# A change to a kernel

A Trainium2 kernel in raw Bass. Each change is traced through the code before it is run; then its result is given, and at the end why.

## The inputs

From the reference program:

~~~python
kernel_name = 'mk_flamingo_gated_d1_seqx_r8_b203c1'
~~~

The reference program's inputs, by name, type and shape:

~~~text
x: float32 [8, 128, 256]
ctx_2048: float32 [8, 128, 256]
g_xattn: float32 [1]
g_ffn: float32 [1]
L0_ffn_w1: float32 [1024, 256]
L0_ffn_b1: float32 [1024]
L0_ffn_w2: float32 [256, 1024]
L0_ffn_b2: float32 [256]
~~~

## The kernel

This version passes the check below.

~~~python
from contextlib import ExitStack
import concourse.bass as bass
from concourse import mybir
F32 = mybir.dt.float32
F32R = mybir.dt.float32r
BF16 = mybir.dt.bfloat16
ALU = mybir.AluOpType
ACT = mybir.ActivationFunctionType
P = 128
def flamingo_gated_block(
    nc: bass.Bass,
    x: bass.AP,
    ctx_kv: bass.AP,
    g_xattn: bass.AP,
    g_ffn: bass.AP,
    w1: bass.AP,
    b1: bass.AP,
    w2: bass.AP,
    b2: bass.AP,
    out: bass.AP,
):
    B, D, N = x.shape
    F = w1.shape[0]
    NC = N // P
    FC = F // P
    TOKENS = B * D
    PAIRS = B // 2
    GROUP = 512
    NG = TOKENS // GROUP
    BPG = GROUP // D
    HALF_W = FC // 2
    SM_SCALE = float(D) ** -0.5
    LN_EPS = 1e-5
    QUANT_EPS = 1e-8
    HALF_MEAN = 0.5 / (F * N)
    assert D == P and N == 2 * P and F % (2 * P) == 0 and TOKENS % GROUP == 0
    with ExitStack() as stack:
        def sb(name, shape, dt=F32):
            return stack.enter_context(nc.sbuf_tensor(name, shape, dt))
        def sem(name):
            return stack.enter_context(nc.semaphore(name))
        x_sb = sb("x_sb", [P, B, N])
        c_sb = sb("c_sb", [P, B, N])
        w1_sb = sb("w1_sb", [P, FC, N])
        w2_sb = sb("w2_sb", [P, NC, F])
        b1_sb = sb("b1_sb", [P, FC])
        b2_sb = sb("b2_sb", [P, N])
        gates = sb("gates", [P, 2])
        ident = sb("ident", [P, P])
        ident16 = sb("ident16", [P, P], BF16)
        ones = sb("ones", [P, P])
        neg_half = sb("neg_half", [P, B])
        stats1 = sb("stats1", [P, B, 6])
        mv1 = sb("mv1", [P, B, 2])
        var1 = sb("var1", [P, B])
        rstd1 = sb("rstd1", [P, B])
        q_sb = sb("q_sb", [P, B, N])
        ctxT = sb("ctxT", [P, B, NC, P])
        PR = 3
        probs = sb("probs", [P, PR, NC, N])
        tg = sb("tg", [P, 2])
        x1 = sb("x1", [P, B, N])
        stats2 = sb("stats2", [P, B, 6])
        mv2 = sb("mv2", [P, B, 2])
        var2 = sb("var2", [P, B])
        rstd2 = sb("rstd2", [P, B])
        z_sb = sb("z_sb", [P, B, N])
        zT_hi = sb("zT_hi", [P, NC, TOKENS], F32R)
        zT_lo = sb("zT_lo", [P, NC, TOKENS], F32R)
        w_abs = sb("w_abs", [P, F * N // P], BF16)
        row_abs = sb("row_abs", [P, 2, 2])
        thr = sb("thr", [P, 2])
        neg_thr = sb("neg_thr", [P, 2])
        below = sb("below", [P, F * N // P], BF16)
        t1 = sb("t1", [P, FC, N], BF16)
        t2 = sb("t2", [P, NC, F], BF16)
        w1T = sb("w1T", [P, NC, FC, P], F32R)
        w2T = sb("w2T", [P, FC, N], F32R)
        GR = 3
        act = sb("act", [P, GR, GROUP])
        act_hi = sb("act_hi", [P, NG, FC, GROUP], F32R)
        act_lo = sb("act_lo", [P, NG, FC, GROUP], F32R)
        b2g = sb("b2g", [P, N])
        x1b = sb("x1b", [P, B, N])
        out_sb = q_sb
        banks = [stack.enter_context(nc.psum_tensor(f"bank{i}", [P, 512], F32)) for i in range(8)]
        score_ps = [banks[0], banks[1]]
        pv_ps = [banks[2], banks[3]]
        tr_ps = [banks[4], banks[5]]
        z_ps = [banks[6], banks[7], banks[6], banks[4]]
        mean_ps = banks[7]
        wt_ps = [banks[4], banks[5], banks[5], banks[4]]
        h_ps = [banks[0], banks[1], banks[6], banks[7]]
        NH = len(h_ps)
        o_ps = [banks[2], banks[3]]
        x_loads = [(0, 1), (1, 2), (2, 4), (4, 8)]
        load_of = [next(i for i, (a, b) in enumerate(x_loads) if a <= n < b) for n in range(B)]
        x_in = [sem(f"x_in{i}") for i in range(len(x_loads))]
        c_in = [sem(f"c_in{i}") for i in range(len(x_loads))]
        w1_in, w2_in = sem("w1_in"), sem("w2_in")
        g1_in, g2_in, b1_in, b2_in = sem("g1_in"), sem("g2_in"), sem("b1_in"), sem("b2_in")
        ident_zero, ident_one, ident_ready, const_ready = (
            sem("ident_zero"), sem("ident_one"), sem("ident_ready"), sem("const_ready"))
        stats1_done, mv1_done, var1_done, rstd1_done, q_done = (
            sem("stats1_done"), sem("mv1_done"), sem("var1_done"), sem("rstd1_done"), sem("q_done"))
        ctx_tr, ctxT_done = sem("ctx_tr"), sem("ctxT_done")
        scores_done, probs_done, pv_done = sem("scores_done"), sem("probs_done"), sem("pv_done")
        tg_done, x1_done = sem("tg_done"), sem("x1_done")
        stats2_done, mv2_done, var2_done, rstd2_done, z_done = (
            sem("stats2_done"), sem("mv2_done"), sem("var2_done"), sem("rstd2_done"), sem("z_done"))
        z_tr, zhi_done, zlo_done = sem("z_tr"), sem("zhi_done"), sem("zlo_done")
        abs_done, mean_done, thr_done = sem("abs_done"), sem("mean_done"), sem("thr_done")
        below_done, below2_done, tern_done = sem("below_done"), sem("below2_done"), sem("tern_done")
        h_free, hi2_done = sem("h_free"), sem("hi2_done")
        w_tr, wT_done = sem("w_tr"), sem("wT_done")
        h_done, act_done, hi_done, lo_done = sem("h_done"), sem("act_done"), sem("hi_done"), sem("lo_done")
        b2g_done, x1b_done, o_done, out_done, stored = (
            sem("b2g_done"), sem("x1b_done"), sem("o_done"), sem("out_done"), sem("stored"))
        x_dram = x.rearrange("b d n -> d b n")
        c_dram = ctx_kv.rearrange("b d n -> d b n")
        out_dram = out.rearrange("b d n -> d b n")
        w1_dram = w1.rearrange("(p j) n -> p j n", j=FC)
        b1_dram = b1.rearrange("(p j) -> p j", j=FC)
        w2_dram = w2.rearrange("(c p) f -> p c f", p=P)
        WCOLS = F * N // P
        BELOW_PART = WCOLS // 8
        w1_flat = w1_sb[:, :, :].rearrange("p j n -> p (j n)")
        w2_flat = w2_sb[:, :, :].rearrange("p c f -> p (c f)")
        t1_flat = t1[:, :, :].rearrange("p j n -> p (j n)")
        t2_flat = t2[:, :, :].rearrange("p c f -> p (c f)")
        HI_ON_VECTOR = [u for u in range(FC) if u % 2 == 0]
        hi_count = [sum(v not in HI_ON_VECTOR for v in range(u + 1)) for u in range(NG * FC)]
        block = stack.enter_context(nc.Block())
        @block.sync
        def _(sp):
            def load_batches(i):
                a, b = x_loads[i]
                sp.dma_start(x_sb[:, a:b, :], x_dram[:, a:b, :]).then_inc(x_in[i], 16)
                sp.dma_start(c_sb[:, a:b, :], c_dram[:, a:b, :]).then_inc(c_in[i], 16)
            load_batches(0)
            load_batches(1)
            load_batches(2)
            sp.dma_start(w1_sb[:, :, :], w1_dram).then_inc(w1_in, 16)
            load_batches(3)
            sp.dma_start(w2_sb[:, :, :], w2_dram).then_inc(w2_in, 16)
            sp.dma_start(b1_sb[:, :], b1_dram).then_inc(b1_in, 16)
            sp.dma_start(b2_sb[:, :], b2.partition_broadcast(P)).then_inc(b2_in, 16)
            for b in range(B):
                sp.wait_ge(out_done, b + 1)
                sp.dma_start(out_dram[:, b, :], out_sb[:, b, :]).then_inc(stored, 16)
            sp.wait_ge(stored, 16 * B)
        @block.gpsimd
        def _(pool):
            nc.gpsimd.memset(ident[:, :], 0.0).then_inc(ident_zero, 1)
            nc.gpsimd.memset(neg_half[:, :], -0.5).then_inc(const_ready, 1)
            pool.wait_ge(ident_zero, 1)
            nc.gpsimd.affine_select(out=ident[:, :], in_=ident[:, :], compare_op=ALU.not_equal, fill=1.0,
                                    base=0, pattern=[[-1, P]], channel_multiplier=1).then_inc(ident_one, 1)
            pool.dma_start(gates[:, 0:1], g_xattn.partition_broadcast(P)).then_inc(g1_in, 16)
            pool.dma_start(gates[:, 1:2], g_ffn.partition_broadcast(P)).then_inc(g2_in, 16)
            def rstd(mv, var, r, mv_sem, var_sem, r_sem, a, b):
                pool.wait_ge(mv_sem, b)
                nc.gpsimd.tensor_scalar(var[:, a:b], mv[:, a:b, 1], LN_EPS, None, ALU.add).then_inc(var_sem, b - a)
                pool.wait_ge(var_sem, b)
                pool.wait_ge(const_ready, 1)
                nc.gpsimd.tensor_tensor(r[:, a:b], var[:, a:b], neg_half[:, a:b], ALU.pow).then_inc(r_sem, b - a)
            def below2(h):
                pool.wait_ge(thr_done, 4)
                if h == 0:
                    pool.wait_ge(tern_done, 2)
                part = slice(h * BELOW_PART, (h + 1) * BELOW_PART)
                nc.gpsimd.tensor_scalar(below[:, part], w2_flat[:, part], neg_thr[:, 1:2], None,
                                        ALU.is_lt).then_inc(below2_done, 1)
            for a, b in ((0, 1), (1, 2), (2, 4), (4, 6), (6, 8)):
                rstd(mv1, var1, rstd1, mv1_done, var1_done, rstd1_done, a, b)
            for b in range(B):
                rstd(mv2, var2, rstd2, mv2_done, var2_done, rstd2_done, b, b + 1)
                if b >= B - 2:
                    below2(b - B + 2)
            for h in range(2, WCOLS // BELOW_PART):
                below2(h)
            pool.wait_ge(b2_in, 16)
            pool.wait_ge(tg_done, 1)
            nc.gpsimd.tensor_scalar(b2g[:, :], b2_sb[:, :], tg[:, 1:2], 1.0, ALU.mult, ALU.mult).then_inc(b2g_done, 1)
            pool.wait_ge(b2g_done, 1)
            for b in range(B):
                pool.wait_ge(x1_done, b + 1)
                nc.gpsimd.tensor_tensor(x1b[:, b, :], x1[:, b, :], b2g[:, :], ALU.add).then_inc(x1b_done, 1)
        @block.scalar
        def _(act_e):
            nc.scalar.preload_act_table(ACT.Sigmoid)
            def ctxT_copy(b):
                act_e.wait_ge(ctx_tr, b + 1)
                nc.scalar.activation(ctxT[:, b, :, :], tr_ps[b % 2][:, 0:N].rearrange("p (c v) -> p c v", c=NC),
                                     ACT.Copy).then_inc(ctxT_done, 1)
            def sigmoid(b):
                act_e.wait_ge(scores_done, b + 1)
                if b >= PR:
                    act_e.wait_ge(pv_done, b - PR + 1)
                nc.scalar.activation(probs[:, b % PR, :, :], score_ps[b % 2][:, :].rearrange("p (c m) -> p c m", c=NC),
                                     ACT.Sigmoid, scale=SM_SCALE).then_inc(probs_done, 1)
            def z_hi(k):
                act_e.wait_ge(z_tr, k + 1)
                nc.scalar.activation(
                    zT_hi[:, :, 2 * k * P:(2 * k + 2) * P].rearrange("p c (b t) -> p b c t", b=2),
                    z_ps[k][:, :].rearrange("p (b c t) -> p b c t", b=2, c=NC), ACT.Copy).then_inc(zhi_done, 1)
            def abs_sum(w, i, h, w_sem):
                act_e.wait_ge(w_sem, 16)
                if 2 * i + h:
                    act_e.wait_ge(abs_done, 2 * i + h)
                part = slice(h * WCOLS // 2, (h + 1) * WCOLS // 2)
                nc.scalar.activation(w_abs[:, part], w[:, part], ACT.Abs,
                                     accum_out=row_abs[:, i, h:h + 1]).then_inc(abs_done, 1)
            def wT_copy(dst, i):
                act_e.wait_ge(w_tr, i + 1)
                nc.scalar.activation(dst, wt_ps[i][:, :].bitcast(BF16), ACT.Copy).then_inc(wT_done, 1)
            def gelu(u):
                g, j = divmod(u, FC)
                act_e.wait_ge(h_done, u + 1)
                if u == 0:
                    act_e.wait_ge(b1_in, 16)
                if u >= GR:
                    act_e.wait_ge(lo_done, u - GR + 1)
                first = nc.scalar.activation(act[:, u % GR, :], h_ps[u % NH][:, :], ACT.Gelu, bias=b1_sb[:, j:j + 1])
                first.then_inc(act_done, 1)
                if u not in HI_ON_VECTOR:
                    nc.scalar.activation(act_hi[:, g, j, :], h_ps[u % NH][:, :], ACT.Gelu,
                                         bias=b1_sb[:, j:j + 1]).then_inc(hi_done, 1)
            for s in range(B + 4):
                if s < B:
                    ctxT_copy(s)
                    sigmoid(s)
                if s == 0:
                    act_e.wait_ge(g1_in, 16)
                    act_e.wait_ge(g2_in, 16)
                    nc.scalar.activation(tg[:, :], gates[:, :], ACT.Tanh).then_inc(tg_done, 1)
                if s in (3, 4):
                    abs_sum(w1_flat, 0, s - 3, w1_in)
                if s in (6, 7):
                    abs_sum(w2_flat, 1, s - 6, w2_in)
                if s in (5, 7, 9):
                    z_hi((s - 5) // 2)
                if s == 8:
                    for c in range(NC):
                        wT_copy(w1T[:, c, :, :].rearrange("p j f -> p (j f)"), c)
            for u in range(NG * FC):
                gelu(u)
                if u == 1:
                    z_hi(3)
                if u == FC - 1:
                    for h in range(2):
                        wT_copy(w2T[:, h * HALF_W:(h + 1) * HALF_W, :].rearrange("p j d -> p (j d)"), 2 + h)
        @block.vector
        def _(dve):
            nc.vector.memset(ones[:, :], 1.0).then_inc(const_ready, 1)
            dve.wait_ge(ident_one, 1)
            nc.vector.tensor_copy(ident16[:, :], ident[:, :]).then_inc(ident_ready, 1)
            def ln_stats(src, stats, mv, s_sem, mv_sem, b):
                nc.vector.bn_stats(stats[:, b, :], src[:, b, :]).then_inc(s_sem, 1)
                dve.wait_ge(s_sem, b + 1)
                nc.vector.bn_aggr(mv[:, b, :], stats[:, b, :]).then_inc(mv_sem, 1)
            def stats_x(b):
                dve.wait_ge(x_in[load_of[b]], 16)
                ln_stats(x_sb, stats1, mv1, stats1_done, mv1_done, b)
            def normed(dst, src, mv, r, r_sem, d_sem, b):
                dve.wait_ge(r_sem, b + 1)
                nc.vector.tensor_scalar(dst[:, b, :], src[:, b, :], mv[:, b, 0:1], r[:, b:b + 1],
                                        ALU.subtract, ALU.mult).then_inc(d_sem, 1)
            def q_of(b):
                normed(q_sb, x_sb, mv1, rstd1, rstd1_done, q_done, b)
            def residual1(b):
                dve.wait_ge(pv_done, b + 1)
                dve.wait_ge(tg_done, 1)
                nc.vector.scalar_tensor_tensor(out=x1[:, b, :], in0=pv_ps[b % 2][:, 0:N], scalar=tg[:, 0:1],
                                               in1=x_sb[:, b, :], op0=ALU.mult, op1=ALU.add).then_inc(x1_done, 1)
                dve.wait_ge(x1_done, b + 1)
                ln_stats(x1, stats2, mv2, stats2_done, mv2_done, b)
            def z_of(b):
                normed(z_sb, x1, mv2, rstd2, rstd2_done, z_done, b)
            def z_lo(k):
                dve.wait_ge(zhi_done, k + 1)
                tokens = slice(2 * k * P, (2 * k + 2) * P)
                nc.vector.tensor_tensor(
                    zT_lo[:, :, tokens].rearrange("p c (b t) -> p b c t", b=2),
                    z_ps[k][:, :].rearrange("p (b c t) -> p b c t", b=2, c=NC),
                    zT_hi[:, :, tokens].bitcast(F32).rearrange("p c (b t) -> p b c t", b=2),
                    ALU.subtract).then_inc(zlo_done, 1)
            def threshold(i):
                dve.wait_ge(mean_done, i + 1)
                nc.vector.tensor_scalar(thr[:, i:i + 1], mean_ps[:, 0:1], HALF_MEAN, 0.5 * QUANT_EPS,
                                        ALU.mult, ALU.max).then_inc(thr_done, 1)
                nc.vector.tensor_scalar(neg_thr[:, i:i + 1], mean_ps[:, 0:1], -HALF_MEAN, -0.5 * QUANT_EPS,
                                        ALU.mult, ALU.min).then_inc(thr_done, 1)
            def ternary1(h):
                part = slice(h * WCOLS // 2, (h + 1) * WCOLS // 2)
                dve.wait_ge(thr_done, 2)
                nc.vector.tensor_scalar(below[:, part], w1_flat[:, part], neg_thr[:, 0:1], None,
                                        ALU.is_lt).then_inc(below_done, 1)
                dve.wait_ge(below_done, h + 1)
                nc.vector.scalar_tensor_tensor(out=t1_flat[:, part], in0=w1_flat[:, part], scalar=thr[:, 0:1],
                                               in1=below[:, part], op0=ALU.is_gt,
                                               op1=ALU.subtract).then_inc(tern_done, 1)
            def ternary2(h):
                part = slice(h * WCOLS // 2, (h + 1) * WCOLS // 2)
                dve.wait_ge(thr_done, 4)
                dve.wait_ge(below2_done, (h + 1) * WCOLS // 2 // BELOW_PART)
                nc.vector.scalar_tensor_tensor(out=t2_flat[:, part], in0=w2_flat[:, part], scalar=thr[:, 1:2],
                                               in1=below[:, part], op0=ALU.is_gt,
                                               op1=ALU.subtract).then_inc(tern_done, 1)
            def act_rest(u):
                g, j = divmod(u, FC)
                dve.wait_ge(act_done, u + 1)
                if u in HI_ON_VECTOR:
                    nc.vector.tensor_copy(act_hi[:, g, j, :], act[:, u % GR, :]).then_inc(hi2_done, 1)
                    dve.wait_ge(hi2_done, HI_ON_VECTOR.index(u) + 1)
                else:
                    dve.wait_ge(hi_done, hi_count[u])
                nc.vector.tensor_tensor(act_lo[:, g, j, :], act[:, u % GR, :], act_hi[:, g, j, :].bitcast(F32),
                                        ALU.subtract).then_inc(lo_done, 1)
            def residual2(b):
                dve.wait_ge(o_done, b + 1)
                dve.wait_ge(x1b_done, b + 1)
                nc.vector.scalar_tensor_tensor(out=out_sb[:, b, :], in0=o_ps[b % 2][:, 0:N], scalar=tg[:, 1:2],
                                               in1=x1b[:, b, :], op0=ALU.mult, op1=ALU.add).then_inc(out_done, 1)
            stats_x(0)
            stats_x(1)
            q_of(0)
            stats_x(2)
            stats_x(3)
            q_of(1)
            for s in range(B + 4):
                if s + 2 < B:
                    q_of(s + 2)
                if s < B - 4:
                    stats_x(s + 4)
                if 2 <= s < B + 2:
                    residual1(s - 2)
                if 3 <= s < B + 3:
                    z_of(s - 3)
                if s == 5:
                    threshold(0)
                    ternary1(0)
                    z_lo(0)
                if s == 6:
                    ternary1(1)
                if s == 7:
                    z_lo(1)
                if s == 8:
                    threshold(1)
                if s == 9:
                    z_lo(2)
            for u in range(NG * FC):
                act_rest(u)
                if u == 1:
                    z_lo(3)
                if u in (2, 4):
                    ternary2((u - 2) // 2)
                if u == FC + 3:
                    residual2(0)
                if u == FC + 5:
                    residual2(1)
            for b in range(2, B):
                residual2(b)
        @block.tensor
        def _(pe):
            def ctx_transposes(b):
                pe.wait_ge(c_in[load_of[b]], 16)
                if b >= 2:
                    pe.wait_ge(ctxT_done, b - 1)
                for c in range(NC):
                    mm = nc.tensor.transpose(tr_ps[b % 2][:, c * P:(c + 1) * P], c_sb[:, b, c * P:(c + 1) * P],
                                             ident[:, :])
                mm.then_inc(ctx_tr, 1)
            def scores(b):
                pe.wait_ge(q_done, b + 1)
                if b >= 2:
                    pe.wait_ge(probs_done, b - 1)
                for c in range(NC):
                    mm = nc.tensor.matmul(score_ps[b % 2][:, c * N:(c + 1) * N], q_sb[:, b, c * P:(c + 1) * P],
                                          c_sb[:, b, :], start=True, stop=True)
                mm.then_inc(scores_done, 1)
            def pv(b):
                pe.wait_ge(ctxT_done, b + 1)
                pe.wait_ge(probs_done, b + 1)
                if b >= 2:
                    pe.wait_ge(x1_done, b - 1)
                for c in range(NC):
                    mm = nc.tensor.matmul(pv_ps[b % 2][:, 0:N], ctxT[:, b, c, :], probs[:, b % PR, c, :],
                                          start=(c == 0), stop=(c == NC - 1))
                mm.then_inc(pv_done, 1)
            def z_transposes(k):
                pe.wait_ge(z_done, 2 * k + 2)
                if k == 1:
                    pe.wait_ge(thr_done, 2)
                if k == 2:
                    pe.wait_ge(zlo_done, 1)
                if k == 3:
                    pe.wait_ge(wT_done, 1)
                for b in range(2):
                    for c in range(NC):
                        mm = nc.tensor.transpose(z_ps[k][:, (2 * b + c) * P:(2 * b + c + 1) * P],
                                                 z_sb[:, 2 * k + b, c * P:(c + 1) * P], ident[:, :])
                mm.then_inc(z_tr, 1)
            def mean(i):
                pe.wait_ge(abs_done, 2 * i + 2)
                pe.wait_ge(const_ready, 2)
                if i == 1:
                    pe.wait_ge(zlo_done, 2)
                for h in range(2):
                    mm = nc.tensor.matmul(mean_ps[:, 0:1], ones[:, :], row_abs[:, i, h:h + 1], start=(h == 0),
                                          stop=(h == 1))
                mm.then_inc(mean_done, 1)
            def w1_transposes():
                pe.wait_ge(tern_done, 2)
                pe.wait_ge(ctxT_done, B)
                for c in range(NC):
                    for j in range(FC):
                        mm = nc.tensor.transpose(wt_ps[c][:, :].bitcast(BF16)[:, j * P:(j + 1) * P],
                                                 t1[:, j, c * P:(c + 1) * P], ident16[:, :])
                    mm.then_inc(w_tr, 1)
            def w2_transposes(h):
                pe.wait_ge(tern_done, 4)
                pe.wait_ge(wT_done, 2)
                if h == 1:
                    pe.wait_ge(zlo_done, 4)
                by_slot = t2[:, :, :].rearrange("p c (f j) -> p c j f", j=FC)
                for j in range(HALF_W):
                    for c in range(NC):
                        mm = nc.tensor.transpose(
                            wt_ps[2 + h][:, :].bitcast(BF16)[:, (j * NC + c) * P:(j * NC + c + 1) * P],
                            by_slot[:, c, h * HALF_W + j, :], ident16[:, :])
                mm.then_inc(w_tr, 1)
            def up(u):
                g, j = divmod(u, FC)
                if j == 0:
                    pe.wait_ge(zlo_done, (g + 1) * BPG // 2)
                if u == 0:
                    pe.wait_ge(wT_done, 2)
                if u >= NH:
                    pe.wait_ge(act_done, u - NH + 1)
                    if u - NH not in HI_ON_VECTOR:
                        pe.wait_ge(hi_done, hi_count[u - NH])
                elif u < 2:
                    pe.wait_ge(probs_done, B)
                elif u == 2:
                    pe.wait_ge(zlo_done, 3)
                else:
                    pe.wait_ge(thr_done, 4)
                tokens = slice(g * GROUP, (g + 1) * GROUP)
                for c in range(NC):
                    for k, part in enumerate((zT_hi, zT_lo)):
                        mm = nc.tensor.matmul(h_ps[u % NH][:, :], w1T[:, c, j, :], part[:, c, tokens],
                                              start=(c == 0 and k == 0), stop=(c == NC - 1 and k == 1))
                mm.then_inc(h_done, 1)
            def down(b):
                g, t = divmod(b, BPG)
                pe.wait_ge(lo_done, (g + 1) * FC)
                if b == 0:
                    pe.wait_ge(wT_done, 4)
                    pe.wait_ge(x1_done, B)
                if b >= 2:
                    pe.wait_ge(out_done, b - 1)
                tokens = slice(t * D, (t + 1) * D)
                for j in range(FC):
                    for k, part in enumerate((act_hi, act_lo)):
                        mm = nc.tensor.matmul(o_ps[b % 2][:, 0:N], part[:, g, j, tokens], w2T[:, j, :],
                                              start=(j == 0 and k == 0), stop=(j == FC - 1 and k == 1))
                mm.then_inc(o_done, 1)
            pe.wait_ge(ident_one, 1)
            for s in range(B + 2):
                if s < B:
                    ctx_transposes(s)
                    scores(s)
                if s >= 2:
                    pv(s - 2)
                if s == 5:
                    mean(0)
                if s == 7:
                    pass
                if s == 8:
                    mean(1)
                    pe.wait_ge(ident_ready, 1)
                    w1_transposes()
                if s in (5, 7, 9):
                    z_transposes((s - 5) // 2)
            for u in range(FC):
                up(u)
                if u == 1:
                    z_transposes(3)
            for h in range(2):
                w2_transposes(h)
            up(FC)
            up(FC + 1)
            down(0)
            up(FC + 2)
            up(FC + 3)
            down(1)
            for u in range(FC + 4, 2 * FC):
                up(u)
            for b in range(2, B):
                down(b)
_INS = ["x", "ctx_2048", "g_xattn", "g_ffn", "L0_ffn_w1", "L0_ffn_b1", "L0_ffn_w2", "L0_ffn_b2"]
def kernel(**inputs):
    import numpy as np
    import concourse.bacc as bacc
    from concourse.bass_utils import run_bass_kernel_spmd
    nc = bacc.Bacc("TRN2", target_bir_lowering=False, num_devices=1)
    arrays, args = {}, []
    for name in _INS:
        a = np.ascontiguousarray(inputs[name])
        arrays[f"in_{name}"] = a
        args.append(nc.dram_tensor(f"in_{name}", a.shape, mybir.dt.from_np(a.dtype), kind="ExternalInput").ap())
    shape = inputs["x"].shape
    args.append(nc.dram_tensor("out_x", shape, F32, kind="ExternalOutput").ap())
    flamingo_gated_block(nc, *args)
    r = run_bass_kernel_spmd(nc, [arrays], core_ids=[0])
    return r.results[0]["out_x"]
~~~

## The check

Each version is built for the chip and then run in the instruction-level simulator with its race detector on. The run must end, and the outputs must be finite and agree with the reference within bounds. A version can fail by a data race, a semaphore race, a deadlock, NaN or inf, wrong values, a read of memory that it has not written, or a refusal by the build. The simulator fills memory that was never written with NaN and refuses most reads of bytes that still belong to an earlier tile.

## Change 1, to the kernel above

~~~diff
--- before.py
+++ after.py
@@ -88,7 +88,7 @@
         pv_ps = [banks[2], banks[3]]
         tr_ps = [banks[4], banks[5]]
         z_ps = [banks[6], banks[7], banks[6], banks[4]]
-        mean_ps = banks[7]
+        mean_ps = [banks[7], banks[6]]
         wt_ps = [banks[4], banks[5], banks[5], banks[4]]
         h_ps = [banks[0], banks[1], banks[6], banks[7]]
         NH = len(h_ps)
@@ -140,8 +140,8 @@
             load_batches(0)
             load_batches(1)
             load_batches(2)
+            load_batches(3)
             sp.dma_start(w1_sb[:, :, :], w1_dram).then_inc(w1_in, 16)
-            load_batches(3)
             sp.dma_start(w2_sb[:, :, :], w2_dram).then_inc(w2_in, 16)
             sp.dma_start(b1_sb[:, :], b1_dram).then_inc(b1_in, 16)
             sp.dma_start(b2_sb[:, :], b2.partition_broadcast(P)).then_inc(b2_in, 16)
@@ -171,7 +171,7 @@
                 part = slice(h * BELOW_PART, (h + 1) * BELOW_PART)
                 nc.gpsimd.tensor_scalar(below[:, part], w2_flat[:, part], neg_thr[:, 1:2], None,
                                         ALU.is_lt).then_inc(below2_done, 1)
-            for a, b in ((0, 1), (1, 2), (2, 4), (4, 6), (6, 8)):
+            for a, b in ((0, 1), (1, 2), (2, 4), (4, 8)):
                 rstd(mv1, var1, rstd1, mv1_done, var1_done, rstd1_done, a, b)
             for b in range(B):
                 rstd(mv2, var2, rstd2, mv2_done, var2_done, rstd2_done, b, b + 1)
@@ -234,12 +234,12 @@
                     act_e.wait_ge(g1_in, 16)
                     act_e.wait_ge(g2_in, 16)
                     nc.scalar.activation(tg[:, :], gates[:, :], ACT.Tanh).then_inc(tg_done, 1)
-                if s in (3, 4):
-                    abs_sum(w1_flat, 0, s - 3, w1_in)
-                if s in (6, 7):
-                    abs_sum(w2_flat, 1, s - 6, w2_in)
+                if s in (4, 5, 6, 7):
+                    abs_sum(*((w1_flat, 0, s - 4, w1_in) if s < 6 else (w2_flat, 1, s - 6, w2_in)))
                 if s in (5, 7, 9):
                     z_hi((s - 5) // 2)
+                if s == B - 1:
+                    nc.scalar.preload_act_table(ACT.Gelu)
                 if s == 8:
                     for c in range(NC):
                         wT_copy(w1T[:, c, :, :].rearrange("p j f -> p (j f)"), c)
@@ -247,7 +247,7 @@
                 gelu(u)
                 if u == 1:
                     z_hi(3)
-                if u == FC - 1:
+                if u == FC + 1:
                     for h in range(2):
                         wT_copy(w2T[:, h * HALF_W:(h + 1) * HALF_W, :].rearrange("p j d -> p (j d)"), 2 + h)
         @block.vector
@@ -255,8 +255,10 @@
             nc.vector.memset(ones[:, :], 1.0).then_inc(const_ready, 1)
             dve.wait_ge(ident_one, 1)
             nc.vector.tensor_copy(ident16[:, :], ident[:, :]).then_inc(ident_ready, 1)
-            def ln_stats(src, stats, mv, s_sem, mv_sem, b):
+            def ln_stats(src, stats, mv, s_sem, mv_sem, b, between=None):
                 nc.vector.bn_stats(stats[:, b, :], src[:, b, :]).then_inc(s_sem, 1)
+                if between:
+                    between()
                 dve.wait_ge(s_sem, b + 1)
                 nc.vector.bn_aggr(mv[:, b, :], stats[:, b, :]).then_inc(mv_sem, 1)
             def stats_x(b):
@@ -268,13 +270,15 @@
                                         ALU.subtract, ALU.mult).then_inc(d_sem, 1)
             def q_of(b):
                 normed(q_sb, x_sb, mv1, rstd1, rstd1_done, q_done, b)
-            def residual1(b):
+            def residual1(b, between):
                 dve.wait_ge(pv_done, b + 1)
                 dve.wait_ge(tg_done, 1)
                 nc.vector.scalar_tensor_tensor(out=x1[:, b, :], in0=pv_ps[b % 2][:, 0:N], scalar=tg[:, 0:1],
                                                in1=x_sb[:, b, :], op0=ALU.mult, op1=ALU.add).then_inc(x1_done, 1)
+                if b >= 1:
+                    z_of(b - 1)
                 dve.wait_ge(x1_done, b + 1)
-                ln_stats(x1, stats2, mv2, stats2_done, mv2_done, b)
+                ln_stats(x1, stats2, mv2, stats2_done, mv2_done, b, between)
             def z_of(b):
                 normed(z_sb, x1, mv2, rstd2, rstd2_done, z_done, b)
             def z_lo(k):
@@ -287,15 +291,17 @@
                     ALU.subtract).then_inc(zlo_done, 1)
             def threshold(i):
                 dve.wait_ge(mean_done, i + 1)
-                nc.vector.tensor_scalar(thr[:, i:i + 1], mean_ps[:, 0:1], HALF_MEAN, 0.5 * QUANT_EPS,
+                nc.vector.tensor_scalar(thr[:, i:i + 1], mean_ps[i][:, 0:1], HALF_MEAN, 0.5 * QUANT_EPS,
                                         ALU.mult, ALU.max).then_inc(thr_done, 1)
-                nc.vector.tensor_scalar(neg_thr[:, i:i + 1], mean_ps[:, 0:1], -HALF_MEAN, -0.5 * QUANT_EPS,
+                nc.vector.tensor_scalar(neg_thr[:, i:i + 1], mean_ps[i][:, 0:1], -HALF_MEAN, -0.5 * QUANT_EPS,
                                         ALU.mult, ALU.min).then_inc(thr_done, 1)
-            def ternary1(h):
+            def below1(h):
                 part = slice(h * WCOLS // 2, (h + 1) * WCOLS // 2)
                 dve.wait_ge(thr_done, 2)
                 nc.vector.tensor_scalar(below[:, part], w1_flat[:, part], neg_thr[:, 0:1], None,
                                         ALU.is_lt).then_inc(below_done, 1)
+            def ternary1(h):
+                part = slice(h * WCOLS // 2, (h + 1) * WCOLS // 2)
                 dve.wait_ge(below_done, h + 1)
                 nc.vector.scalar_tensor_tensor(out=t1_flat[:, part], in0=w1_flat[:, part], scalar=thr[:, 0:1],
                                                in1=below[:, part], op0=ALU.is_gt,
@@ -326,35 +332,40 @@
             stats_x(1)
             q_of(0)
             stats_x(2)
+            q_of(1)
             stats_x(3)
-            q_of(1)
-            for s in range(B + 4):
-                if s + 2 < B:
-                    q_of(s + 2)
-                if s < B - 4:
-                    stats_x(s + 4)
-                if 2 <= s < B + 2:
-                    residual1(s - 2)
-                if 3 <= s < B + 3:
-                    z_of(s - 3)
-                if s == 5:
+            stats_x(4)
+            q_of(2)
+            q_of(3)
+            for b in range(5, B):
+                stats_x(b)
+            for b in range(4, B):
+                q_of(b)
+            def extra(b):
+                if b == 3:
                     threshold(0)
+                    below1(0)
+                if b == 4:
                     ternary1(0)
+                    below1(1)
+                if b == 5:
                     z_lo(0)
-                if s == 6:
+                if b == 6:
+                    threshold(1)
+                if b == 7:
+                    z_lo(1)
+            for b in range(B):
+                residual1(b, (lambda: extra(b)) if b >= 3 else None)
+                if b == 5:
                     ternary1(1)
-                if s == 7:
-                    z_lo(1)
-                if s == 8:
-                    threshold(1)
-                if s == 9:
-                    z_lo(2)
+            z_lo(2)
+            z_of(B - 1)
             for u in range(NG * FC):
                 act_rest(u)
                 if u == 1:
                     z_lo(3)
-                if u in (2, 4):
-                    ternary2((u - 2) // 2)
+                if u in (4, 7):
+                    ternary2((u - 4) // 3)
                 if u == FC + 3:
                     residual2(0)
                 if u == FC + 5:
@@ -393,7 +404,7 @@
                 if k == 1:
                     pe.wait_ge(thr_done, 2)
                 if k == 2:
-                    pe.wait_ge(zlo_done, 1)
+                    pe.wait_ge(thr_done, 4)
                 if k == 3:
                     pe.wait_ge(wT_done, 1)
                 for b in range(2):
@@ -405,9 +416,9 @@
                 pe.wait_ge(abs_done, 2 * i + 2)
                 pe.wait_ge(const_ready, 2)
                 if i == 1:
-                    pe.wait_ge(zlo_done, 2)
+                    pe.wait_ge(zlo_done, 1)
                 for h in range(2):
-                    mm = nc.tensor.matmul(mean_ps[:, 0:1], ones[:, :], row_abs[:, i, h:h + 1], start=(h == 0),
+                    mm = nc.tensor.matmul(mean_ps[i][:, 0:1], ones[:, :], row_abs[:, i, h:h + 1], start=(h == 0),
                                           stop=(h == 1))
                 mm.then_inc(mean_done, 1)
             def w1_transposes():
@@ -445,7 +456,7 @@
                 elif u == 2:
                     pe.wait_ge(zlo_done, 3)
                 else:
-                    pe.wait_ge(thr_done, 4)
+                    pe.wait_ge(zlo_done, 2)
                 tokens = slice(g * GROUP, (g + 1) * GROUP)
                 for c in range(NC):
                     for k, part in enumerate((zT_hi, zT_lo)):
@@ -467,30 +478,32 @@
                                               start=(j == 0 and k == 0), stop=(j == FC - 1 and k == 1))
                 mm.then_inc(o_done, 1)
             pe.wait_ge(ident_one, 1)
-            for s in range(B + 2):
-                if s < B:
-                    ctx_transposes(s)
-                    scores(s)
+            for s in range(B):
+                ctx_transposes(s)
+                scores(s)
                 if s >= 2:
                     pv(s - 2)
-                if s == 5:
+                if s == 4:
                     mean(0)
-                if s == 7:
+                if s in (5, 7):
+                    z_transposes((s - 5) // 2)
+                if s == 6:
                     pass
-                if s == 8:
-                    mean(1)
-                    pe.wait_ge(ident_ready, 1)
-                    w1_transposes()
-                if s in (5, 7, 9):
-                    z_transposes((s - 5) // 2)
-            for u in range(FC):
+            pv(B - 2)
+            pe.wait_ge(ident_ready, 1)
+            w1_transposes()
+            pv(B - 1)
+            mean(1)
+            up(0)
+            up(1)
+            z_transposes(2)
+            up(2)
+            up(3)
+            z_transposes(3)
+            for u in range(4, FC + 2):
                 up(u)
-                if u == 1:
-                    z_transposes(3)
             for h in range(2):
                 w2_transposes(h)
-            up(FC)
-            up(FC + 1)
             down(0)
             up(FC + 2)
             up(FC + 3)
~~~

### Trace

1. The diff, hunk by hunk.
   - `mean_ps` becomes a list, banks 7 and 6.
   - Sync: `load_batches(3)` is issued before w1.
   - Pool: the rstd1 groups (4,6) and (6,8) merge into (4,8).
   - Scalar: w1 `abs_sum` moves from s=3,4 to s=4,5. w2 stays at s=6,7. A Gelu table preload is added at s=7.
   - Scalar: the w2T copies move from u=FC-1 to u=FC+1.
   - Vector: `ln_stats` gets a `between` hook, and `residual1` now calls `z_of(b-1)`. `ternary1` is split into `below1` and `ternary1`. The stats/q prologue and the main loop are reordered, and `ternary2` moves to u=4,7.
   - Tensor: the waits of `z_transposes(2)`, `mean(1)` and `up(3)` change. `mean(0)` moves from s=5 to s=4. `mean(1)`, the w1 transposes, `pv(7)`, `up`, and `z_transposes(2)` and `(3)` are reordered.

2. Sizes. The code uses B=8 (x_loads ends at 8) and N=256. `wt_ps[c]` holds FC*128 bf16 values in a 2 KiB bank, so FC=8 fits, and HALF_W=4. No buffer grows.

3. Sync order. Each load has its own semaphore (`x_in[i]`, `c_in[i]`, `w1_in`), so moving `load_batches(3)` alters time only. This closes.

4. Vector prologue against Pool. Does the (4,8) group block? Pool waits `mv1_done` 8. Vector issues stats 0,1,q0,2,q1,3,4,q2,q3,5,6,7 and then q4..q7. q0 needs `rstd1_done` 1 from group (0,1), and q1 needs 2 from (1,2). q2 and q3 need group (2,4), whose wait is `mv1_done` 4, reached after stats_x(3). q4 needs group (4,8), whose wait is reached after stats_x(7). No cycle exists here. `neg_half` is ready: Pool's `mv1_done` wait follows Vector's wait on `ident_one`, which Pool raises after its `neg_half` memset.

5. First trips on Tensor and Scalar. At s=0, PE does transposes(0) and scores(0), and ACT does `ctxT_copy(0)`, `sigmoid(0)` and the Tanh. At s=2, PE waits `ctxT_done` 1 and `probs_done` 1, both from ACT s=0, then pv(0) waits `ctxT_done` 1 and `probs_done` 1. At s=4, transposes(4) waits `ctxT_done` 3, scores(4) waits `probs_done` 3 and `q_done` 5, and pv(2) waits `x1_done` 1. Vector gives `x1_done` 1 in residual1(0), which needs `pv_done` 1. All of these are met, so PE reaches the end of its s=4 body with `ctx_tr`=5 and `scores_done`=5.

6. Now `mean(0)`, called under `if s == 4:`. Its first line is `pe.wait_ge(abs_done, 2 * i + 2)`, which for i=0 needs `abs_done` >= 2. Who supplies 2? Only `abs_sum` increments the semaphore, by 1 per call. ACT runs `abs_sum(*((w1_flat, 0, s - 4, w1_in) if s < 6 else ...))` for s=4 (h=0) and s=5 (h=1). At s=4 ACT does `ctxT_copy(4)` (needs `ctx_tr` 5, met), `sigmoid(4)` (needs `scores_done` 5 and `pv_done` 2, met) and the first `abs_sum`, giving `abs_done`=1.

7. Can ACT reach the second call? The body at s=5 begins with `ctxT_copy(5)`, whose wait is `act_e.wait_ge(ctx_tr, b + 1)`, that is `ctx_tr` >= 6. That increment comes from `ctx_transposes(5)`, which PE issues at s=5, after `mean(0)` in its program. PE stands in `mean(0)` wanting `abs_done` 2, and ACT stands in `ctxT_copy(5)` wanting `ctx_tr` 6. Could another increment stand in? `ctx_tr` is incremented only in `ctx_transposes`, once per batch, and `abs_done` only in `abs_sum`. Neither wait can be met by anything else. In the old order, abs_sum h=1 ran at ACT s=4 and mean(0) at PE s=5 after ctx_transposes(5), so PE was never ahead of it. The new order closes a two-engine cycle on every schedule.

8. Could a race appear before that point? Vector `z_of(b-1)` inside `residual1(b)` waits `rstd2_done` b, which follows `mv2_done` b, so mv2 of the earlier batch is complete. x1 for b-1 was waited on earlier by `x1_done`. Vector reaches residual1(2) using pv(2). For residual1(3), `pv_done` 4 needs pv(3), which is at PE s=5 and never arrives, so `threshold(0)` and `below1` are not reached. pv banks 2 and 3 keep their `x1_done` guard. transposes(4) writes bank 4 after `ctxT_done` 3, and scores(4) writes bank 0 after `probs_done` 3. No new unordered access is found in the executed prefix.

9. Remaining places, briefly. `mean(1)` writes bank 6 after `zlo_done` 1, which covers the z_ps[0] reads. `z_transposes(2)` rewrites bank 6 after `thr_done` 4, which covers both threshold reads. `up(3)` writes bank 7 after `zlo_done` 2. w2 transposes after up(9), with ACT's copies after gelu(9), agree in order: up(8) and up(9) need act_done 5 and 6, and `ternary2` at u=4 and u=7 precedes any act_rest that needs w2 work. `below` is rewritten by Pool only after `tern_done` 2. These places show no earlier fault.

10. Operands: `mean_ps[i][:, 0:1]` is fp32 PSUM in both uses, legal for a matmul output and a Vector read. The Gelu preload resembles the existing Sigmoid preload. Nothing here suggests a refusal by the build.

11. Weighing. The cycle of steps 6 and 7 rests on two explicit waits with one producer each, independent of timing, and it comes before any of the later reordered phases. The Trainium skill's page on debugging hangs names an unsatisfiable set of semaphore waits as a usual cause of a hang. The forecast is a deadlock: PE in `mean(0)`, ACT in `ctxT_copy(5)`, the other engines then waiting behind them.

Verdict before the run: it deadlocks (chance of passing: 2 in 100).

### Result

The version deadlocked.

~~~text
DeadlockException: Deadlock detected!
simulate(): machine quiescent with 7 timeline(s) still parked — deadlock:
  Core 0: PE waits for ACT, ACT waits for PE.
  Core 0: PE is stuck at I-599 (EventSemaphore, just before kernel.py:421): abs_done (Sem138) is 1 and must be >= 2. ACT I-225 (Activation, kernel.py:212) would add 1, but comes 4 instructions after I-219, where ACT is stuck; 2 more instructions would add to it.
  Core 0: ACT is stuck at I-219 (Activation, kernel.py:194): ctx_tr (Sem123) is 5 and must be >= 6. PE I-605 (Matmult, kernel.py:382) would add 1, but comes 5 instructions after I-599, where PE is stuck; 2 more instructions would add to it.
  Core 0: SP is stuck at I-65 (DMACopy, kernel.py:150): out_done (Sem155) is 0 and must be >= 1. DVE I-512 (TensorScalarPtr, kernel.py:329) would add 1, but comes 67 instructions after I-396, where DVE is stuck; 7 more instructions would add to it.
  Core 0: DVE is stuck at I-396 (EventSemaphore, just before kernel.py:276): pv_done (Sem127) is 3 and must be >= 4. PE I-614 (Matmult, kernel.py:399) would add 1, but comes 11 instructions after I-599, where PE is stuck; 4 more instructions would add to it.
  Core 0: PL is stuck at I-127 (TensorScalarPtr, kernel.py:163): mv2_done (Sem131) is 3 and must be >= 4. DVE I-408 (BNStatsAggregate, kernel.py:263) would add 1, but comes 7 instructions after I-396, where DVE is stuck; 4 more instructions would add to it.
~~~

## Trying a fix

Steps 6 and 7 found this fault: abs_done is 1 of 2 at PE's I-599 and ctx_tr is 5 of 6 at ACT's I-219. Moving mean(0) to s=5 puts it behind ctx_transposes(5) and keeps ACT's new w1 abs_sum schedule.

~~~diff
--- before.py
+++ after.py
@@ -484,5 +484,5 @@
                 if s >= 2:
                     pv(s - 2)
-                if s == 4:
+                if s == 5:
                     mean(0)
                 if s in (5, 7):
~~~

Before mean(0), PE now supplies ctx_tr 6, scores_done 6 and pv_done 4, so ACT can finish its s=5 abs_sum and Vector can reach threshold(0). The new risk is a hidden fault in the later reordered phases. There threshold(1) sits before mv2_done 7, but mean(1) needs only x1_done 6 and tern_done 2 by way of pv(7) and w1_transposes. The reuse of banks 6 and 7 is guarded, so a pass is likely. Chance of passing: 92 in 100.

The patched version passed the check.

The run confirms that the cycle is gone and that the later phases end with right values in the simulator; the patched version was not run on a chip. The patch cures the fault and gives up one part of the change, `mean(0)` one trip earlier. Returning the w1 `abs_sum` halves to s=3 and s=4 is another place. The forecast's "`mean(1)` needs only" is false: it also waits for `abs_done` 4, `zlo_done` 1 and `const_ready` 2.

## Why change 1 failed

The rule that decides the case is that each engine's program runs its waits in order, so a wait cannot be met by an increment that lies behind it through another engine. It shows in the code and the message. In the first kernel `mean(0)` stood at s=5, behind `ctx_transposes(5)`, and both w1 halves ran by s=4.

A chip would hang too (not run): the Trainium skill's page on debugging hangs names unsatisfiable semaphore waits as a cause.

The trace in hindsight. The forecast was right, by the real cause. Steps 6 and 7 decided it, and both hold.

Step 2's FC=8 follows from the printed shape of `L0_ffn_w1`, and a 2 KiB bank read whole as bf16 into FC*128 columns gives it too. Step 10 rested on likeness to the Sigmoid preload, and the run got past the build, which settles that. The reordered later phases in step 9 were not reached in the failing run. The patched version keeps all of them and passes, which bears out the step's reading for the simulator.

To carry over. When a wait moves earlier on one engine, or an increment that it counts moves later on another, count the increments available at that point, and check whether the missing one sits behind a wait that the stalled engine itself must satisfy later.
